# A change to a kernel

A Trainium2 kernel in Tile. Each change is traced through the code before it is run; then its result is given, and at the end why.

## The inputs

The reference program's inputs, by name, type and shape:

~~~text
x: float32 [4, 16, 16, 1024]
L0_conv_Wq: float32 [1024, 1024]
L0_conv_Wk: float32 [1024, 256]
L0_conv_Wv: float32 [1024, 256]
L0_conv_q_gamma: float32 [1024]
L0_conv_q_beta: float32 [1024]
L0_conv_q_mean: float32 [1024]
L0_conv_q_var: float32 [1024]
L0_conv_v_gamma: float32 [256]
L0_conv_v_beta: float32 [256]
L0_conv_v_mean: float32 [256]
L0_conv_v_var: float32 [256]
L0_conv_rel_pos_emb: float32 [31, 31, 256, 1]
L1_attn_W_attn: float32 [3072, 1024]
L1_attn_b_attn: float32 [3072]
L1_attn_W_proj: float32 [1024, 1024]
L1_attn_b_proj: float32 [1024]
L1_ffn_gate_w: float32 [1024, 8]
L1_ffn_gate_b: float32 [8]
L1_ffn_expert_w: float32 [8, 1024, 1024]
L1_ffn_expert_b: float32 [8, 1024]
~~~

## The kernel

This version passes the check below. Parts that the changes do not touch are left out, as marked.

~~~python
from contextlib import ExitStack
import concourse.bass as bass
import concourse.tile as tile
from concourse import mybir
from concourse.bass import ts
from concourse.masks import make_causal_mask, make_identity, make_upper_triangular
from concourse._compat import with_exitstack
F32 = mybir.dt.float32
I32 = mybir.dt.int32
AF = mybir.ActivationFunctionType
ALU = mybir.AluOpType
AX = mybir.AxisListType
PSUM = bass.MemoryType.PSUM
P = 128
C = 1024
NC = C // P
B = 4
M = 256
TOK = B * M
NT = TOK // P
HEADS0 = 4
BH = B * HEADS0
SIDE = 16
REL = 2 * SIDE - 1
BAND = 4
BANDS = ((3, 4), (2, 5), (1, 6), (0, 7))
GROUP = 32
H = 16
D = C // H
NPAIR = H // 2
E = 8
HALF = 512
BN_EPS = 0.001
EPS = 1e-5
NEG = -1e29
THRESHOLD = 0.1
Q = 4
LEFT = 96
SLOTS = 4 * P + LEFT
SHORT = (0, E - 1)
@with_exitstack
def kernel_body(
    ctx: ExitStack,
# ... lines 44 to 51 left out
    q_mean: bass.AP,
    q_var: bass.AP,
    v_gamma: bass.AP,
    v_beta: bass.AP,
    v_mean: bass.AP,
    v_var: bass.AP,
    embT: bass.AP,
    W_attnT: bass.AP,
    b_qk: bass.AP,
    b_v: bass.AP,
    W_projT: bass.AP,
    b_proj: bass.AP,
    gate_w: bass.AP,
    gate_b: bass.AP,
    expert_w: bass.AP,
    expert_b: bass.AP,
    out: bass.AP,
):
    nc = tc.nc
    def pool(stack, name, bufs=1, **kw):
# ... lines 72 to 78 stand in the diff
    def big_tile(n, name, shape=(NC, TOK)):
        return big[n].tile([P, *shape], F32, tag="big", name=name)
    def w_tile(name, *parts, home=None, queue=nc.sync):
        w = (home or wpool).tile([P, NC, HALF], F32, tag="w", name=name)
        at = 0
        for part in parts:
            n = part.shape[1]
            queue.dma_start(w[:, :, at : at + n], part.rearrange("(c p) n -> p c n", p=P))
            at += n
        return w
    def mm(name):
        return ps.tile([P, HALF], F32, tag="mm", name=name)
    def tr(name):
        return ps.tile([P, HALF], F32, tag="tr", name=name)
    def inverse_root(dst, var, eps):
        nc.vector.tensor_scalar(dst, var, eps, None, ALU.add)
        nc.scalar.activation(dst, dst, AF.Sqrt)
        nc.vector.reciprocal(dst, dst)
    ident = const.tile([P, P], F32, tag="ident", name="ident")
    make_identity(nc, ident)
    x_home = ExitStack()
    x_pool = pool(x_home, "x_pool", side="right")
    dram = ctx.enter_context(tc.tile_pool(name="dram", bufs=1, space=bass.MemoryType.DRAM))
    x_rows = dram.tile([TOK, C], F32, name="x_rows")
# ... lines 103 to 107 left out
    def normalised(row, of, mean, rstd):
        less = small.tile([P, 1], F32, tag="ln_less", name="ln_less")
        done = nc.vector.scalar_tensor_tensor(less, mean, -1.0, rstd, ALU.mult, ALU.mult)
        nc.scalar.activation(
            row.rearrange("p (f c i) -> p c f i", f=Q, c=NC),
            of.rearrange("p (c f i) -> p c f i", c=NC, f=Q),
            AF.Identity,
            bias=less,
            scale=rstd,
        )
        return done
    def quarters_of(rows, row):
        for f in range(Q):
            nc.sync.dma_start(row[ts(f, 32), :, :], rows[:, f, :].rearrange("(g j) c -> j g c", j=32))
# ... lines 122 to 127 left out
    def layer_norm(ln, t, on_pe=False):
        stats = small.tile([P, 2, 6], F32, tag="ln_stats", name=f"ln1_stats{t}")
        for j in range(2):
            nc.vector.bn_stats(stats[:, j, :], xs[t][:, ts(j, HALF)])
        mv = small.tile([P, 2], F32, tag="ln_mv", name=f"ln1_mv{t}")
        nc.vector.bn_aggr(mv, stats)
        rstd = small.tile([P, 1], F32, tag="ln_rstd", name=f"ln1_rstd{t}")
        inverse_root(rstd, mv[:, 1:2], EPS)
        if on_pe:
            less = small.tile([P, 1], F32, tag="ln_less", name=f"ln1_less{t}")
            nc.vector.scalar_tensor_tensor(less, mv[:, 0:1], -1.0, rstd, ALU.mult, ALU.mult)
            for j in range(2):
                nc.scalar.activation(ln[:, ts(j, HALF)], xs[t][:, ts(j, HALF)], AF.Identity, bias=less, scale=rstd)
            return
        normalised(ln, xs[t], mv[:, 0:1], rstd)
    def turn_by_rows(ln, t, quarters, turns):
        rows = turns.tile([P, Q, C // Q], F32, tag="rows", name=f"ln1_rows{t}")
        nc.sync.dma_start(rows.rearrange("n f c -> n (f c)"), ln)
        quarters_of(rows, quarters)
    def turn_on_pe(ln, banks):
        for j, pt in enumerate(banks):
            for c in range(4):
                nc.tensor.transpose(pt[:, ts(c, P)], ln[:, (4 * j + c) * P : (4 * j + c + 1) * P], ident)
    def turned_on_pe(dst, t, banks):
        for j, pt in enumerate(banks):
            nc.scalar.copy(dst[:, 4 * j : 4 * j + 4, ts(t, P)], pt.rearrange("p (c n) -> p c n", c=4))
    in_order, bp_home = ExitStack(), ExitStack()
    with ExitStack() as layer0:
# ... lines 156 to 163 left out
        for i, a in enumerate((v_gamma, v_beta, v_mean, v_var)):
# ... lines 165 to 168 left out
        with ExitStack() as projection:
# ... lines 170 to 174 left out
            first_root = small.tile([P, 1], F32, tag="first_root", name="first_root", bufs=1)
# ... lines 176 to 180 left out
            at = 0
            for band in (b for both in BANDS for b in both):
                rows = min(BAND, REL - BAND * band)
                nc.sync.dma_start(
                    emb[:, :, at : at + rows, :].rearrange("p c i j -> p c (i j)"),
                    embT[:, :, BAND * REL * band : (BAND * band + rows) * REL],
                )
                at += rows
            chunks = {}
            def group_means(c):
                stats = small.tile([P, B, 6], F32, tag="gn_stats", name=f"gn_stats{c}")
                mv = small.tile([P, B, 2], F32, tag="gn_mv", name=f"gn_mv{c}")
                for b in range(B):
                    nc.vector.bn_stats(stats[:, b, :], xn[:, c, ts(b, M)])
                    nc.vector.bn_aggr(mv[:, b, :], stats[:, b, :])
                pm = tr(f"gn_pm{c}")
                nc.tensor.matmul(pm[:, :B], average, mv[:, :, 0], start=True, stop=True)
                chunks[c] = mv, pm
            def group_spreads(c):
                mv, pm = chunks[c]
                mean = small.tile([P, B], F32, tag="gn_mean", name=f"gn_mean{c}")
                nc.vector.tensor_copy(mean, pm[:, :B])
                spread = small.tile([P, B], F32, tag="gn_spread", name=f"gn_spread{c}")
# ... lines 204 to 206 left out
                pv = tr(f"gn_pv{c}")
                nc.tensor.matmul(pv[:, :B], average, spread, start=True, stop=True)
                chunks[c] = mean, pv
            def group_norm(c):
                mean, pv = chunks[c]
                rstd = small.tile([P, B], F32, tag="gn_rstd", name=f"gn_rstd{c}")
                inverse_root(rstd, pv[:, :B], EPS)
                less = small.tile([P, B], F32, tag="gn_less", name=f"gn_less{c}")
                nc.vector.scalar_tensor_tensor(less, mean, -1.0, rstd, ALU.mult, ALU.mult)
                for b in range(B):
                    nc.scalar.activation(
                        xn[:, c, ts(b, M)],
                        xn[:, c, ts(b, M)],
                        AF.Identity,
                        bias=less[:, b : b + 1],
                        scale=rstd[:, b : b + 1],
# ... lines 223 to 233 left out
            def q_out(pq, kc, t, q_s=None):
                if q_s is None:
                    q_s = projw.tile([P, HALF], F32, tag="q_s", name=f"q_s{kc}_{t}", bufs=3)
                nc.vector.tensor_mul(q_s, pq, q_scale[:, ts(kc, HALF)])
                for hl in range(2):
                    rows = slice(hl * 64, hl * 64 + 64)
                    for kl in range(2):
                        (nc.gpsimd if kl == hl else nc.vector).tensor_add(
                            q0[kl * 64 : kl * 64 + 64, kc, :, :, 2 * t + hl].rearrange("p i j -> p (i j)"),
                            q_s[rows, ts(kl, M)],
                            q_shift[rows, kc * HALF + kl * M : kc * HALF + (kl + 1) * M],
                        )
            two = ps.tile([P, 2, HALF], F32, tag="sc", name="pq_two", bufs=1)
            early = [mm(f"pq0_{t}") for t in range(3)] + [two[:, 0, :], two[:, 1, :], tr("pq1_2")]
            def keep_warm(n):
                for _ in range(n):
                    nc.tensor.matmul(early[0][:, :P], average, average, start=True, stop=True)
            with tc.manual_schedule():
# ... lines 252 to 257 left out
                for c in range(NC):
                    for t, pq in enumerate(early):
# ... lines 260 to 262 left out
                        elif t == (3 if c == 0 else 2) and c + 1 < NC:
                            group_spreads(c + 1)
                            group_norm(c + 1)
                    if c == NC - 4:
                        nc.vector.tensor_scalar(var_q, var_q, BN_EPS, None, ALU.add)
                        nc.scalar.activation(var_q, var_q, AF.Sqrt)
                    elif NC - 4 < c < NC - 1:
                        n = c - (NC - 3)
                        nc.vector.reciprocal(var_q[:, ts(n, M)], var_q[:, ts(n, M)])
                nc.vector.reciprocal(var_q[:, HALF:], var_q[:, HALF:])
                batch_norms()
            for t, pq in enumerate(early):
                q_out(pq, t // 3, t % 3)
            for kc in range(2):
                pq = mm(f"pq{kc}_3")
# ... lines 278 to 292 left out
            for n in (1, 2, 3, 5, 4, 7, 6):
                for pair, ((a11, a12, a21, a22), (c11, c12, c21, c22), (s1, s2, s3, s4)) in enumerate(pairs):
# ... lines 295 to 316 left out
                    if n == 6:
                        q_out(c12, 1, 4 + 2 * pair, c12)
                        q_out(c21, 0, 5 + 2 * pair, c21)
                        q_out(c22, 1, 5 + 2 * pair, c22)
# ... lines 321 to 323 left out
                elif n == 3:
                    nc.vector.tensor_sub(b22, b22, b11)
                    nc.vector.tensor_sub(b21, b21, b22)
            w_kv = w_tile("w_kv", Wk, Wv)
            k_q = l0.tile([P, B, 2, M], F32, tag="k_q", name="k_q")
            for t in range(NT):
                b, kc = divmod(t, 2)
                pk = (tr if t % 2 else mm)(f"pk{t}")
                for c in range(NC):
                    for kl in range(2):
                        nc.tensor.matmul(
                            pk[kl * 64 : kl * 64 + 64, :M],
                            xn[:, c, ts(b, M)].rearrange("p (d r) -> p r d", r=4)[:, 2 * kc + kl, :],
                            w_kv[:, c, :M],
# ... lines 338 to 340 left out
                top = small.tile([P, 1], F32, tag="k_top", name=f"k_top{t}")
                nc.vector.tensor_reduce(top, pk[:, :M], AX.X, ALU.max, negate=True)
                k_e = projw.tile([P, M], F32, tag="k_e", name=f"k_e{t}")
                total = small.tile([P, 1], F32, tag="k_total", name=f"k_total{t}")
                nc.scalar.activation(k_e, pk[:, :M], AF.Exp, bias=top, accum_out=total)
                nc.vector.reciprocal(total, total)
                nc.vector.tensor_scalar(k_q[:, b, kc, :], k_e, total, None, ALU.mult)
        def content(b, ih):
            heads = slice(b * HEADS0, b * HEADS0 + HEADS0)
            for mh in range(2):
                pc = (tr if mh else mm)(f"pc{ih}_{b}_{mh}")
# ... lines 352 to 366 left out
        def bands(k, half, band, n, first, T):
            rows = min(BAND, REL - BAND * band)
            for i in range(n):
                ni = first + i
                start = SIDE - 1 - ni
                for mh in range(2):
                    lo = max(BAND * band - start, mh * S2)
                    hi = min(BAND * band + rows - start, mh * S2 + S2)
                    if lo < hi:
                        at = half * 64 + (lo + start - BAND * band) * SIDE
                        to = s0[(lo - mh * S2) * SIDE : (hi - mh * S2) * SIDE, mh, ni, :, :]
                        moves.append((k, ni, to, T[at : at + (hi - lo) * SIDE, i, :, :]))
# ... lines 379 to 383 left out
        for k, ((low, high), T) in enumerate(zip(BANDS, homes)):
# ... lines 385 to 391 left out
            for n0 in range(0, SIDE, group):
                pT = mm(f"pT{k}_{n0}")
                out_T = pT[:, : group * BH * n_i].rearrange("p (j i h) -> p j i h", j=group, h=BH)
                for g in range(group):
                    nj = n0 + g
                    at = SIDE - 1 - nj
                    rows = sum(both) // SIDE
                    window = tpool.tile([P, 2, rows, SIDE], F32, tag="window", name=f"window{k}_{nj}", bufs=6, padded_shape=[P, 2, S2, SIDE])
                    (nc.vector if k > 1 and nj % 2 else nc.gpsimd).tensor_copy(window, emb[:, :, S2 * k : S2 * k + rows, at : at + SIDE])
# ... lines 401 to 411 left out
            for half, band in enumerate((low, high)):
# ... lines 413 to 417 left out
        a11, a12, a21, a22 = (w_kv[:, 4 * j : 4 * j + 4, M + i * P : M + (i + 1) * P] for i in range(2) for j in range(2))
        b11, b12, b21, b22 = (xn[:, 4 * j : 4 * j + 4, ts(l, HALF)] for j in range(2) for l in range(2))
        c11, c12, c21, c22 = (v_T[:, i, ts(l, HALF)] for i in range(2) for l in range(2))
        s_w = tpool.tile([P, 3, NC // 2, P], F32, tag="s_w", name="s_w", bufs=1)
        s1, s2, s4 = (s_w[:, i, :, :] for i in range(3))
        sums_of_A(a11, a12, a21, a22, s1, s2, s4)
        def v_product(n, a, b):
            bank = (mm if n % 2 else tr)(f"pv_{n}")
# ... lines 426 to 429 left out
        nc.scalar.copy(c22, p1)
        nc.vector.tensor_copy(c21, p1)
        nc.vector.tensor_sub(b11, b12, b11)
        p2 = v_product(2, a12, b21)
        nc.vector.tensor_add(c11, p2, c22)
        nc.vector.tensor_sub(b12, b12, b22)
        p3 = v_product(3, s4, b22)
        nc.vector.tensor_add(c12, p3, c22)
# ... lines 438 to 440 left out
        nc.vector.tensor_add(c12, p5, c12)
        nc.vector.tensor_add(c22, p5, c22)
        p7 = v_product(7, a21, b12)
        nc.vector.tensor_add(c21, p7, c21)
        nc.vector.tensor_add(c22, p7, c22)
        p6 = v_product(6, s2, b22)
        for to in (c12, c21, c22):
            nc.vector.tensor_add(to, p6, to)
        p4 = v_product(4, a22, b21)
        nc.vector.tensor_add(c21, p4, c21)
        for j in range(2):
            for th in range(2):
                nc.scalar.activation(
# ... lines 454 to 456 left out
                    bias=vp[:, 1, j : j + 1],
                    scale=vp[:, 0, j : j + 1],
                )
        x_at = x_pool.tile([P, NT, C], F32, tag="x", name="x_at")
        xs = [x_at[:, t, :] for t in range(NT)]
        late = pool(x_home, "late", 2, side="right")
        tiles = [(b, nt) for nt in (1, 0) for b in range(B)]
        for b, nt in tiles:
            t = 2 * b + nt
            nc.gpsimd.dma_start(xs[t], x[ts(t, P), :])
        ln1 = big_tile(1, "ln1")
        turns = layer0.enter_context(tc.tile_pool(name="turns0", bufs=3, space=bass.MemoryType.DRAM))
        ln_rows = wpool.tile([P, 4, C], F32, tag="w", name="ln_rows")
# ... lines 470 to 472 left out
        def spread(i):
            b, nt = tiles[i]
            t = 2 * b + nt
            if i == 0:
                content(b, nt)
            if i + 1 < NT:
                content(*tiles[i + 1])
            for hp in range(2):
                py = mm(f"py{t}_{hp}")
                for hl in range(2):
                    bh = b * HEADS0 + 2 * hp + hl
                    for mh in range(2):
                        nc.tensor.matmul(
                            py[:, ts(hl, M)],
                            s0[:, mh, ts(nt, S2), :, bh].rearrange("p i j -> p (i j)"),
                            v_T[:, mh, ts(b, M)],
# ... lines 489 to 493 left out
        def turn_quarters(i):
            of, quarters = to_turn[i]
            turn(ln1[:, :, ts(of, P)], quarters)
        spare = [
            of[:, :C].rearrange("p (f c) -> p f c", f=Q)
            for of in (emb.rearrange("p c i j -> p (c i j)"), s_w.rearrange("p a c n -> p (a c n)"))
        ]
        in_order.enter_context(tc.manual_schedule())
        for i in range(NT - 1):
            t = spread(i)
            quarters = None
            if i < NT - 2:
                if i < NT - 4:
                    quarters = spare[i % 2]
                else:
                    quarters = late.tile([P, Q, C // Q], F32, tag="xg", name=f"ln1_quarters{t}")
            to_turn.append((t, quarters))
            layer_norm(ln_rows[:, i % 3, :], t, i >= NT - 2)
            if i >= 2:
                turn_quarters(i - 2)
            if i < NT - 2:
                turn_by_rows(ln_rows[:, i % 3, :], t, quarters, turns)
                if i == 3:
                    w_v = [w_tile("w_v0", W_attnT[:, 2 * C : 2 * C + HALF])]
                nc.gpsimd.tensor_add(xs[t], xs[t], bp)
                nc.gpsimd.dma_start(x_rows[ts(t, P), :], xs[t])
            else:
                nc.sync.dma_start(x_rows[ts(t, P), :], xs[t])
        t = spread(NT - 1)
        nc.sync.dma_start(x_rows[ts(t, P), :], xs[t])
        s_v = big_tile(0, "s_v", (2, 3, NC // 2, M))
# ... lines 525 to 531 stand in the diff
        v1 = [l1.tile([P, NT, M], F32, tag=f"v1_{g}", name=f"v1_{g}") for g in range(4)]
        b11, b12, b21, b22 = (ln1[:, 4 * j : 4 * j + 4, ts(l, HALF)] for j in range(2) for l in range(2))
        n_products = 0
        def product(name, stationary, moving, n, tag=None):
            nonlocal n_products
            n_products += 1
            bank = (tag or (mm if n_products % 2 else tr))(name)[:, :n]
            for c in range(NC // 2):
                nc.tensor.matmul(bank, stationary(c), moving(c), start=(c == 0), stop=(c == NC // 2 - 1))
            return bank
        def blocks_v(r):
            return [w_v[r][:, 4 * j : 4 * j + 4, ts(i, M)] for i in range(2) for j in range(2)]
        def one(r, t, n, tag=None):
            a11, a12, s3, a22 = blocks_v(r)
            s1, s2, s4 = (s_v[:, r, i, :, :] for i in range(3))
            a = (a11, a12, s4, a22, s1, s2, s3)[n - 1]
            b = {1: b11, 2: b21, 3: b22, 7: b12}[n] if n in (1, 2, 3, 7) else T[{4: 2, 5: 0, 6: 1}[n]]
            return product(f"pv{r}_{t}_{n}", lambda c: b[:, c, ts(t, P)], lambda c: a[:, c, :], M, tag)
        def homes(r, t):
            return [v1[2 * r + i][:, 4 * l + t, :] for i in range(2) for l in range(2)]
# ... lines 552 to 554 left out
        def second(r, t, bank):
            c11, c12, c21, c22 = homes(r, t)
            nc.vector.tensor_add(c11, bank, c22)
        def sums_of_B(some):
            def of(block):
                return block.rearrange("p c (u o n) -> p c u o n", o=2, n=P)[:, :, :, some, :]
            d11, d12, d21, d22, t0, t1, t2 = (of(block) for block in (b11, b12, b21, b22, *T))
# ... lines 562 to 567 left out
        def others_v(r, t):
            c11, c12, c21, c22 = homes(r, t)
            nc.vector.tensor_add(c22, one(r, t, 6), c22)
            nc.vector.tensor_add(c21, one(r, t, 7), c22)
            nc.vector.tensor_add(c12, c12, c22)
            p5 = one(r, t, 5)
            nc.vector.tensor_add(c12, p5, c12)
            nc.vector.tensor_add(c22, p5, c21)
            nc.vector.tensor_add(c21, one(r, t, 4), c21)
# ... lines 577 to 581 left out
        seconds = [first(0, 1, tr, tr), first(0, 3, mm, tr)]
        layer_norm(ln_rows[:, (NT - 1) % 3, :], t, True)
        two = ps.tile([P, 2, HALF], F32, tag="sc", name="ln_two", bufs=1)
# ... lines 585 to 587 left out
        turn_quarters(NT - 3)
        for done in seconds:
            second(*done)
        second(*first(0, 0, mm, mm))
        banks = tr("ln_pt0"), mm("ln_pt1")
        turn_on_pe(ln_rows[:, (NT - 1) % 3, :], banks)
        turned_on_pe(ln1, t, banks)
        second(*first(0, 2, tr, tr))
        x_home.close()
        sums = ExitStack()
        s_pool = pool(sums, "s_pool", 2, side="right")
        l1w = pool(attention, "l1w", 2)
        T = [s_pool.tile([P, NC // 2, HALF], F32, tag=f"T{i}", name=f"T{i}", bufs=1) for i in range(3)]
        w_v.append(w_tile("w_v1", W_attnT[:, 2 * C + HALF :]))
        in_time = (1, 3, 0, 2)
        odd, even = sums_of_B(1), sums_of_B(0)
        next(odd), next(odd), next(even)
        for t in in_time:
            nc.scalar.copy(homes(0, t)[1], one(0, t, 3))
        for t in in_time:
# ... lines 608 to 616 stand in the diff
        nc.gpsimd.tensor_sub(step_qk, bqk[:, NPAIR:], bqk[:, :NPAIR])
        in_order.close()
        for t in range(4):
            second(*first(1, t))
        for t in range(4):
# ... lines 622 to 628 stand in the diff
        def sums_qk(pair):
            S[pair] = s_pool.tile([P, 3, NC // 2, P], F32, tag="S", name=f"S_qk{pair}")
            sums_of_A(*blocks_qk(pair), *(S[pair][:, i, :, :] for i in range(3)))
# ... lines 632 to 642 stand in the diff
            a, b = {
                1: (a11, b11),
                2: (a12, b21),
                3: (s4, b22),
                4: (a22, T[2]),
                5: (s1, T[0]),
                6: (s2, T[1]),
                7: (s3, b12),
            }[n]
            of = product(f"pqk{pair}_{n}", lambda c: a[:, c, :], lambda c: b[:, c, :], HALF)
            if n == 1:
                nc.scalar.activation(c22, of, AF.Identity, bias=bqk[:, pair : pair + 1])
# ... lines 655 to 820 stand in the diff
    table = rows.rearrange("t (f c) -> (t f) c", f=Q)
    keep_pool = pool(ctx, "keep")
    gather = keep_pool.tile([P, E, NT * Q], I32, tag="gather", name="gather")
    slot = keep_pool.tile([P, E, 2, NT], F32, tag="slot", name="slot")
    add = keep_pool.tile([P, E, NT], I32, tag="add", name="add")
    most_i = keep_pool.tile([P, 1], I32, tag="most_i", name="most_i")
    lists = ps.tile([P, 2, HALF], F32, tag="sc", name="lists", bufs=1)
    weights = ExitStack()
    w_even, t_pool = pool(weights, "w_even", 2), pool(weights, "t_pool")
    def half_weights(e, r, home, name="w_e", queue=nc.sync):
        return w_tile(f"{name}{e}_{r}", expert_w[e][:, ts(r, HALF)], home=home, queue=queue)
    def expert_bias(e, home, name="w_e", tag="bias", bufs=1, queue=nc.sync):
        bias = home.tile([P, Q, C // Q], F32, tag=tag, name=f"{name}_bias{e}", bufs=bufs).rearrange("p a b -> p (a b)")
        queue.dma_start(bias, expert_b[e].partition_broadcast(P))
        return bias
    def fetch(e, k, home, name="w_e", bufs=None, slots=P):
        row = home.tile([P, Q, C // Q], F32, tag="xg", name=f"{name}_xg{e}_{k}", bufs=bufs)
        for g in range(slots // 32):
            nc.gpsimd.indirect_dma_start(
                out=row[:, g, :],
                out_offset=None,
                in_=table[: (TOK - P) * Q, :] if e in SHORT else table,
                in_offset=bass.IndirectOffsetOnAxis(ap=gather[:, e, k * Q + g : k * Q + g + 1], axis=0),
            )
        return row
    def weighted(gate, row_T, w, bias, home, name, between={}):
        y = home.tile([P, C], F32, tag="ye", name=f"{name}_ye", bufs=3)
        for j in range(2):
            pe = mm(f"{name}_pe{j}")
            for c in range(NC):
                nc.tensor.matmul(pe, row_T[:, c, :], w[j][:, c, :], start=(c == 0), stop=(c == NC - 1))
                between.get((j, c), lambda: None)()
            between.get(j, lambda: None)()
            nc.vector.tensor_add(y[:, ts(j, HALF)], pe, bias[:, ts(j, HALF)])
            nc.scalar.mul(y[:, ts(j, HALF)], y[:, ts(j, HALF)], gate())
        return y
    def add_rows(e, k, y, slots=P):
        nc.gpsimd.indirect_dma_start(
            out=out[: TOK - P, :] if e in SHORT else out,
            out_offset=bass.IndirectOffsetOnAxis(ap=add[:slots, e, k : k + 1], axis=0),
            in_=y[:slots, :],
            in_offset=None,
            compute_op=ALU.add,
        )
    def by_rows(e, tiles, w, bias, home, name):
        tiles = list(tiles)
# ... lines 867 to 873 left out
        def turned(k, row):
            row_T = home.tile([P, NC, P], F32, tag="row_T", name=f"{name}_xg_T{e}_{k}", bufs=3)
            turn(row_T, row)
            return row_T
        fetched = [fetch(e, k, home, name) for k in tiles[:2]]
        ready = [turned(tiles[0], fetched[0])]
        for n, k in enumerate(tiles):
            if n + 2 < len(tiles):
                fetched.append(fetch(e, tiles[n + 2], home, name))
            if n + 1 < len(tiles):
                ready.append(turned(tiles[n + 1], fetched[n + 1]))
            add_rows(e, k, weighted(lambda: gates(k), ready[n], w, bias, home, f"{name}{e}_{k}"))
    with ExitStack() as gating:
# ... lines 887 to 891 left out
        for g in range(Q):
# ... lines 893 to 900 left out
        nc.vector.tensor_scalar(
            from_end, token.unsqueeze(2).to_broadcast([P, NT, E]), -1.0, TOK - 1.0, ALU.mult, ALU.add
# ... lines 903 to 906 left out
        for f in range(Q):
# ... lines 908 to 910 left out
        copies = l2.tile([P, Q, Q, 32], F32, tag="copies", name="copies")
        nc.vector.memset(copies, 0.0)
        for g in range(Q):
            nc.vector.tensor_copy(
                copies[ts(g, 32), g, :, :], ident[ts(g, 32), ts(g, 32)].unsqueeze(1).to_broadcast([32, Q, 32])
            )
        before = l2.tile([P, P], F32, tag="before", name="before")
        make_upper_triangular(nc, before, diag=False)
# ... lines 919 to 923 left out
        def first_stats(t):
            half_stats[t] = small.tile([P, 2, 6], F32, tag="ln_stats", name=f"ln2_stats{t}")
            nc.vector.bn_stats(half_stats[t][:, 0, :], xs[t][:, :HALF])
        def normalise(t):
# ... lines 928 to 931 left out
            mv = small.tile([P, 2], F32, tag="ln_mv", name=f"ln2_mv{t}")
            nc.vector.bn_aggr(mv, stats)
            rstd = small.tile([P, 1], F32, tag="ln_rstd", name=f"ln2_rstd{t}")
            inverse_root(rstd, mv[:, 1:2], EPS)
            row = l2w.tile([P, C], F32, tag="ye", name=f"row{t}", bufs=3)
            if t < NT - 2:
                normalised(row, xs[t], mv[:, 0:1], rstd)
                nc.sync.dma_start(rows[ts(t, P), :], row)
                row = l2w.tile([P, Q, C // Q], F32, tag="xg", name=f"quarters{t}")
                quarters_of(rows[ts(t, P), :].rearrange("n (f c) -> n f c", f=Q), row)
            else:
                for j in range(2):
                    half = slice(j * HALF, j * HALF + HALF)
                    nc.vector.tensor_scalar(row[:, half], xs[t][:, half], mv[:, 0:1], rstd, ALU.subtract, ALU.mult)
            nc.sync.dma_start(out[ts(t, P), :], xs[t])
            return row
        def turn_rows(t, row):
            row_T = l2w.tile([P, NC, P], F32, tag="row_T", name=f"row_T{t}", bufs=3)
# ... lines 950 to 952 left out
            for j in range(2):
                pt = tr(f"row{t}_pt{j}")
# ... lines 955 to 957 left out
            by_quarter = l2w.tile([P, Q, C // Q], F32, tag="xg", name=f"by_quarter{t}")
            nc.scalar.copy(
                by_quarter.rearrange("p f (c i) -> p c f i", c=NC),
                row.rearrange("p (c f i) -> p c f i", c=NC, f=Q),
            )
            nc.sync.dma_start(rows[ts(t, P), :], by_quarter.rearrange("p f c -> p (f c)"))
            return row_T
        def gate_sums(tiles):
            n = len(tiles)
            parts = tr(f"parts{tiles[0]}")[:, : n * P]
            for i, t in enumerate(tiles):
                for c in range(NC):
                    nc.tensor.matmul(
                        parts[ts(c % Q, 32), ts(i, P)], gw[:, c, :], turned_rows[t][:, c, :], start=(c < Q), stop=(c >= Q)
                    )
            sums = l2w.tile([P, n * P], F32, tag="ye", name=f"sums{tiles[0]}", bufs=3, padded_shape=[P, C])
# ... lines 974 to 977 left out
        def gate(tiles, sums):
            n = len(tiles)
            pg = tr(f"pg{tiles[0]}")
# ... lines 981 to 983 left out
            nc.vector.tensor_copy(
                listed[:, :, :, 0], token[:, tiles[0] : tiles[0] + n].unsqueeze(2).to_broadcast([P, n, E])
            )
            weight = listed[:, :, :, 1]
            top, fix, keep = of_tiles("g_top", n), of_tiles("g_fix", n), of_tiles("g_keep", n, E)
            nc.vector.tensor_add(
                weight, pg[:, : n * E].rearrange("p (n e) -> p n e", n=n), gb.unsqueeze(1).to_broadcast([P, n, E])
            )
            nc.vector.tensor_reduce(top, weight, AX.X, ALU.max, negate=True)
            if n == 1:
                nc.scalar.activation(weight, weight, AF.Exp, bias=top)
            else:
                nc.vector.tensor_add(weight, weight, top.unsqueeze(2).to_broadcast([P, n, E]))
                nc.scalar.activation(weight, weight, AF.Exp)
            return listed, top, fix, keep
        def thresholds(listed, top, fix, keep):
            weight = listed[:, :, :, 1]
            all_of = top.unsqueeze(2).to_broadcast([P, top.shape[1], E])
            nc.vector.tensor_reduce(top, weight, AX.X, ALU.add)
            nc.vector.reciprocal(top, top)
# ... lines 1004 to 1006 left out
            nc.vector.tensor_reduce(top, weight, AX.X, ALU.add)
            nc.vector.tensor_scalar(fix, top, 0.0, None, ALU.is_equal)
            nc.vector.tensor_add(top, top, fix)
            nc.vector.reciprocal(top, top)
            nc.vector.tensor_mul(weight, weight, all_of)
            return listed, keep
        def place(tiles, listed, keep):
            n, t0 = len(tiles), tiles[0]
            for i, t in enumerate(tiles):
                nc.vector.tensor_add(kept[:, t + 1, :], kept[:, t, :], keep[:, i, :])
            pp = tr(f"pp{t0}")[:, : n * E]
# ... lines 1018 to 1022 left out
            nc.vector.tensor_scalar(slot, keep, -1.0, 1.0, ALU.mult, ALU.add)
            nc.vector.tensor_mul(slot, slot, from_end[:, t0 : t0 + n, :])
            nc.vector.tensor_add(slot, slot, pp.rearrange("p (n e) -> p n e", n=n))
            at = l2w.tile([P, 3, n, E], I32, tag="at", name=f"at{t0}", padded_shape=[P, 3, 3, E])
# ... lines 1027 to 1088 left out
        def stage(n, t):
            tiles = together[t]
# ... lines 1091 to 1136 left out
        def load_table(function):
            of = small.tile([P, 1], F32, tag="first", name="first", bufs=1)
# ... lines 1139 to 1184 left out
        w, bias, step, T, T3, A, S = {0: w0}, {0: bias0[0]}, {}, {}, {}, {}, {}
# ... lines 1186 to 1207 left out
        last = SLOTS // P
        def get(e, k):
            row[e, k] = fetch(e, k, two, bufs=3, slots=LEFT if k == last else P)
# ... lines 1211 to 1219 left out
        def row_sums(e, pair):
            S[e, pair] = two.tile([P, 3, NC // 2, P], F32, tag="S", name=f"S{e}_{pair}")
            blocks = (A[e, pair][:, i, 4 * j : 4 * j + 4, :] for i in range(2) for j in range(2))
# ... lines 1223 to 1229 left out
            p1, u2, u3, u4, u5 = (two.tile([P, HALF], F32, tag="U", name=f"U{i}_{name}", bufs=5) for i in range(5))
# ... lines 1231 to 1260 left out
        def left_over(e):
            d = e - 1
            between = {0: lambda: (fourth_sum(e), put(e, 1), get(e, 3)), 1: lambda: row_sums(e, 0)}
            get(e, 2)
            y_d, y_e = (l2w.tile([P, C], F32, tag="ye", name=f"left{e}_{i}", bufs=3) for i in range(2))
            for j in range(2):
                bank = (tr if j else mm)(f"left{e}_{j}")
                for c in range(NC):
                    a = A[d, last][:, c, :] if j == 0 or c < NC // 2 else A[d, "sum"][:, c - NC // 2, :]
                    for i in range(Q):
                        stationary, of = (a[:, ts(i, 32)], d) if i < Q - 1 else (A[e, last][:, c, 64:LEFT], e)
# ... lines 1272 to 1280 left out
            for j in range(2):
# ... lines 1282 to 1291 left out
                other = two.tile([P, HALF], F32, tag="U", name=f"other{e}_{j}", bufs=5)
# ... lines 1293 to 1299 left out
        with tc.manual_schedule():
# ... lines 1301 to 1330 left out
            for e in range(E):
# ... lines 1332 to 1335 left out
                between = {
# ... lines 1337 to 1356 left out
                if e + 1 < E:
                    bias[e + 1] = expert_bias(e + 1, l2w, tag="xg", bufs=2)
                    between = {
# ... lines 1360 to 1371 left out
                else:
                    between = {
# ... lines 1374 to 1391 left out
    with tc.If(count > SLOTS), ExitStack() as rest:
        w_rest, l3 = pool(rest, "w_rest", 4), pool(rest, "l3", 3)
        for e in range(E):
            w_e = [half_weights(e, r, w_rest, "w_r") for r in range(2)]
            tiles = range(SLOTS // P, NT - 1 if e in SHORT else NT)
# ... lines 1397 to 1399 left out
    def get(name):
        return np.asarray(inputs[name])
# ... lines 1402 to 1431 left out
def kernel(**inputs):
# ... lines 1433 to 1437 left out
    for name, a in _laid_out(inputs).items():
        a = np.ascontiguousarray(a)
        arrays[f"in_{name}_dram"] = a
        args.append(nc.dram_tensor(f"in_{name}_dram", a.shape, mybir.dt.from_np(a.dtype), kind="ExternalInput").ap())
    args.append(nc.dram_tensor("out_0_dram", (TOK, C), F32, kind="ExternalOutput").ap())
# ... lines 1443 to 1446 left out
~~~

## The check

Each version is built for the chip and then run in the instruction-level simulator with its race detector on. The run must end, and the outputs must be finite and agree with the reference within bounds. A version can fail by a data race, a semaphore race, a deadlock, NaN or inf, wrong values, a read of memory that it has not written, or a refusal by the build. The simulator fills memory that was never written with NaN and refuses most reads of bytes that still belong to an earlier tile. Tile gives a tile its slot at its first write; tiles of one tag take their slots in the order in which the code first writes them, while other ready work may be reordered; a deadlock over slots is found when the kernel is built.

## Change 1, to the kernel above

~~~diff
--- before.py
+++ after.py
@@ -72,7 +72,13 @@
         return stack.enter_context(tc.tile_pool(name=name, bufs=bufs, reuse_waits="tile", **kw))
     const = pool(ctx, "const")
     small = pool(ctx, "small", 4)
-    ps = ctx.enter_context(tc.tile_pool(name="ps", bufs=3, space=PSUM))
+    bank_home = ctx.enter_context(ExitStack())
+    ps = None
+    def share_banks(name, each):
+        nonlocal ps
+        bank_home.close()
+        ps = bank_home.enter_context(tc.tile_pool(name=name, bufs=each, reuse_waits="tile", space=PSUM))
+    share_banks("ps", 3)
     right, left = (ctx.enter_context(ExitStack()) for _ in range(2))
     big = [pool(right, "big0", side="right"), pool(left, "big1")]
     wpool = pool(right, "wpool", 2, side="right")
@@ -525,7 +531,7 @@
     with ExitStack() as attention:
         l1 = pool(attention, "l1")
         turns = attention.enter_context(tc.tile_pool(name="turns", bufs=3, space=bass.MemoryType.DRAM))
-        mask = l1.tile([P, 3, P], F32, tag="mask", name="mask")
+        mask = l1.tile([P, P], F32, tag="mask", name="mask")
         bqk = l1.tile([P, 2 * NPAIR], F32, tag="bqk", name="bqk")
         step_qk = l1.tile([P, NPAIR], F32, tag="step_qk", name="step_qk")
         bv = l1.tile([P, NPAIR], F32, tag="bv", name="bv")
@@ -608,9 +614,7 @@
             others_v(0, t)
             if t == 1:
                 next(even)
-        nc.gpsimd.memset(mask[:, 1, :], 0.0)
-        make_causal_mask(nc, mask[:, 0, :], NEG)
-        make_causal_mask(nc, mask[:, 2, :], NEG)
+        make_causal_mask(nc, mask, NEG)
         nc.gpsimd.dma_start(bqk, b_qk)
         nc.gpsimd.dma_start(bv, b_v.rearrange("(n p) -> p n", p=P))
         sums_v(1, nc.gpsimd)
@@ -622,7 +626,10 @@
             nc.scalar.copy(homes(1, t)[1], one(1, t, 3))
         for t in range(4):
             others_v(1, t)
-        w_qk, qk, S, U = {}, {}, {}, {}
+        w_qk, qk, S = {}, {}, {}
+        def load_qk(g):
+            w_qk[g] = w_tile(f"w_qk{g}", W_attnT[:, ts(g, M)], W_attnT[:, C + g * M : C + (g + 1) * M])
+        load_qk(0)
         def blocks_qk(pair):
             g, at = pair // 2, (pair % 2) * P
             return [w_qk[g][:, 4 * j : 4 * j + 4, i * M + at : i * M + at + P] for i in range(2) for j in range(2)]
@@ -632,11 +639,8 @@
         def project_qk(pair, n):
             g = pair // 2
             if n == 1:
-                if pair % 2 == 0:
-                    w_qk[g] = w_tile(f"w_qk{g}", W_attnT[:, ts(g, M)], W_attnT[:, C + g * M : C + (g + 1) * M])
                 qk[pair] = l1w.tile([P, 2, TOK], F32, tag="qk", name=f"qk{pair}")
-                if pair not in S:
-                    sums_qk(pair)
+                sums_qk(pair)
             a11, a12, s3, a22 = blocks_qk(pair)
             s1, s2, s4 = (S[pair][:, i, :, :] for i in range(3))
             c11, c12, c21, c22 = (qk[pair][:, i, ts(l, HALF)] for i in range(2) for l in range(2))
@@ -655,166 +659,163 @@
             elif n == 2:
                 nc.vector.tensor_add(c11, of, c22)
             elif n == 6:
+                nc.vector.tensor_add(c12, of, c22)
+            elif n == 7:
+                nc.vector.scalar_tensor_tensor(c22, of, step_qk[:, pair : pair + 1], c12, ALU.add, ALU.add)
+            elif n == 4:
+                nc.vector.tensor_add(c21, of, c22)
+            elif n == 5:
+                nc.vector.tensor_add(c12, of, c12)
                 nc.vector.tensor_add(c22, of, c22)
-            elif n == 7:
-                nc.vector.scalar_tensor_tensor(c12, of, step_qk[:, pair : pair + 1], c22, ALU.add, ALU.add)
-            elif n == 4:
-                nc.vector.tensor_add(c21, of, c12)
-            elif n == 5:
-                U[pair] = l1w.tile([P, HALF], F32, tag="U", name=f"U_qk{pair}", bufs=1)
-                nc.vector.tensor_add(U[pair], of, c22)
-                nc.vector.tensor_add(c22, of, c12)
             else:
-                nc.vector.tensor_add(c12, of, U[pair])
-        def scores(pair, b):
-            psc = ps.tile([P, 2, HALF], F32, tag="sc", name=f"sc{pair}_{b}", bufs=1)
-            for qt in (1, 0):
-                for h in range(2):
-                    part = slice(h * D, h * D + D)
-                    nc.tensor.matmul(
-                        psc[:, h, qt * P : qt * P + (qt + 1) * P],
-                        qk[pair][part, 0, b * M + qt * P : b * M + (qt + 1) * P],
-                        qk[pair][part, 1, b * M : b * M + (qt + 1) * P],
-                        start=True,
-                        stop=True,
-                    )
-            s = l1w.tile([P, 2, 3 * P], F32, tag="s", name=f"s{pair}_{b}", bufs=1)
-            by_quarter = l1w.tile([P, Q, 6, 32], F32, tag="s_q", name=f"s_q{pair}_{b}")
-            def blocks(h, qt):
-                return by_quarter[:, :, 3 * h + qt : 3 * h + 1 + 2 * qt, :].rearrange("p f b i -> p b f i")
-            nc.vector.scalar_tensor_tensor(
-                s,
-                psc[:, :, : 3 * P],
-                1.0 / D**0.5,
-                mask.rearrange("p a b -> p (a b)").unsqueeze(1).to_broadcast([P, 2, 3 * P]),
-                ALU.mult,
-                ALU.add,
-            )
-            top = small.tile([P, 2, 2], F32, tag="top", name=f"top{pair}_{b}")
-            total = small.tile([P, 2, 2], F32, tag="total", name=f"total{pair}_{b}")
+                nc.vector.tensor_add(c12, of, c12)
+        def scores(d):
+            psc = ps.tile([P, 4, HALF], F32, tag="sc", name=f"sc{d}", bufs=1)
+            for k, (pair, b) in enumerate(doubles[d]):
+                for qt in (1, 0):
+                    for h in range(2):
+                        part = slice(h * D, h * D + D)
+                        nc.tensor.matmul(
+                            psc[:, 2 * k + h, qt * P : qt * P + (qt + 1) * P],
+                            qk[pair][part, 0, b * M + qt * P : b * M + (qt + 1) * P],
+                            qk[pair][part, 1, b * M : b * M + (qt + 1) * P],
+                            start=True,
+                            stop=True,
+                        )
+            by_quarter = l1w.tile([P, Q, 12, 32], F32, tag="s_q", name=f"s_q{d}", bufs=1)
+            def blocks(k, qt):
+                return by_quarter[:, :, 3 * k + qt : 3 * k + 1 + 2 * qt, :].rearrange("p f b i -> p b f i")
+            last = psc.rearrange("p k (t n) -> p k t n", t=2)[:, :, :, :P]
+            nc.vector.tensor_add(last, last, mask.unsqueeze(1).unsqueeze(1).to_broadcast([P, 4, 2, P]))
+            top = small.tile([P, 2, 4], F32, tag="top", name=f"top{d}")
+            total = small.tile([P, 2, 4], F32, tag="total", name=f"total{d}")
             for qt in range(2):
                 cols = slice(qt * P, qt * P + (qt + 1) * P)
-                nc.vector.tensor_reduce(top[:, qt, :], s[:, :, cols], AX.X, ALU.max, negate=True)
-                for h in range(2):
+                nc.vector.tensor_reduce(top[:, qt, :], psc[:, :, cols], AX.X, ALU.max, negate=True)
+            nc.vector.tensor_scalar(top, top, 1.0 / D**0.5, None, ALU.mult)
+            for k in range(4):
+                for qt in range(2):
+                    cols = slice(qt * P, qt * P + (qt + 1) * P)
                     nc.scalar.activation(
-                        blocks(h, qt),
-                        s[:, h, cols].rearrange("p (b f i) -> p b f i", f=Q, i=32),
+                        blocks(k, qt),
+                        psc[:, k, cols].rearrange("p (b f i) -> p b f i", f=Q, i=32),
                         AF.Exp,
-                        bias=top[:, qt, h : h + 1],
-                        accum_out=total[:, qt, h : h + 1],
+                        bias=top[:, qt, k : k + 1],
+                        scale=1.0 / D**0.5,
+                        accum_out=total[:, qt, k : k + 1],
                     )
             return blocks, total, by_quarter
-        def scored(pair, b, blocks, total, by_quarter):
+        def scored(d, blocks, total, by_quarter):
             nc.vector.reciprocal(total, total)
-            for h in range(2):
+            for k in range(4):
                 for qt in range(2):
                     nc.gpsimd.tensor_mul(
-                        blocks(h, qt),
-                        blocks(h, qt),
-                        total[:, qt, h : h + 1].unsqueeze(2).unsqueeze(3).to_broadcast([P, 1 + qt, Q, 32]),
+                        blocks(k, qt),
+                        blocks(k, qt),
+                        total[:, qt, k : k + 1].unsqueeze(2).unsqueeze(3).to_broadcast([P, 1 + qt, Q, 32]),
                     )
-            rows = turns.tile([P, Q, 6 * 32], F32, tag="rows", name=f"s_rows{pair}_{b}")
+            rows = turns.tile([P, Q, 12 * 32], F32, tag="rows", name=f"s_rows{d}")
             nc.sync.dma_start(rows.rearrange("q f r -> q (f r)"), by_quarter.rearrange("p f b i -> p (f b i)"))
-            s_rows = l1w.tile([P, Q, 6 * 32], F32, tag="s_rows", name=f"s_rows{pair}_{b}")
+            s_rows = l1w.tile([P, Q, 12 * 32], F32, tag="s_rows", name=f"s_rows{d}", bufs=1)
             for f in range(Q):
                 nc.sync.dma_start(s_rows[ts(f, 32), :, :], rows[:, f, :].rearrange("(g j) r -> j g r", j=32))
             return s_rows
-        def turned(pair, b, s_rows):
-            s_T = l1w.tile([P, 2, 3 * P], F32, tag="s_T", name=f"s_T{pair}_{b}", bufs=1)
+        def turned(d, s_rows):
+            s_T = l1w.tile([P, 4, 3 * P], F32, tag="s_T", name=f"s_T{d}", bufs=1)
             nc.vector.transpose(
-                s_T.rearrange("p h (b g j) -> p g (h b) j", b=3, g=Q),
+                s_T.rearrange("p k (b g j) -> p g (k b) j", b=3, g=Q),
                 s_rows.rearrange("p g (b i) -> p g b i", i=32),
             )
             return s_T
-        def values(pair, b, s_T):
-            g, off = pair // 2, (pair % 2) * P
-            pa = mm(f"pa{pair}_{b}")
-            for kt in range(2):
-                for h in range(2):
-                    nc.tensor.matmul(
-                        pa[h * D : h * D + D, kt * P : M],
-                        v1[g][:, 2 * b + kt, off + h * D : off + (h + 1) * D],
-                        s_T[:, h, 2 * kt * P : (kt + 2) * P],
-                        start=(kt == 0),
-                        stop=(kt == 1),
-                    )
-            nc.vector.tensor_scalar(y_T[:, pair, ts(b, M)], pa[:, :M], bv[:, pair : pair + 1], None, ALU.add)
+        def values(d, s_T):
+            pa = mm(f"pa{d}").rearrange("p (k n) -> p k n", k=2)
+            for k, (pair, b) in enumerate(doubles[d]):
+                g, off = pair // 2, (pair % 2) * P
+                for kt in range(2):
+                    for h in range(2):
+                        nc.tensor.matmul(
+                            pa[h * D : h * D + D, k, kt * P :],
+                            v1[g][:, 2 * b + kt, off + h * D : off + (h + 1) * D],
+                            s_T[:, 2 * k + h, 2 * kt * P : (kt + 2) * P],
+                            start=(kt == 0),
+                            stop=(kt == 1),
+                        )
+            (pair, b), (other, _) = doubles[d]
+            if pair == other:
+                nc.vector.tensor_scalar(
+                    y_T[:, pair, b * M : (b + 2) * M],
+                    pa.rearrange("p k n -> p (k n)"),
+                    bv[:, pair : pair + 1],
+                    None,
+                    ALU.add,
+                )
+            else:
+                for k, (pair, b) in enumerate(doubles[d]):
+                    nc.vector.tensor_scalar(y_T[:, pair, ts(b, M)], pa[:, k, :], bv[:, pair : pair + 1], None, ALU.add)
         y_T = big_tile(0, "y_T")
         w_p = []
-        def project_out(t, j, between={}):
-            po = mm(f"po{t}_{j}")
+        def project_out(t, j, between={}, in_turn=False):
+            po = (tr if in_turn and j == t % 2 else mm)(f"po{t}_{j}")
             for c in range(NC):
                 nc.tensor.matmul(po, y_T[:, c, ts(t, P)], w_p[j][:, c, :], start=(c == 0), stop=(c == NC - 1))
                 between.get(c, lambda: None)()
             nc.vector.tensor_add(xs[t][:, ts(j, HALF)], xs[t][:, ts(j, HALF)], po)
-        order = (1, 2, 6, 7, 4, 5, 3)
-        steps = [(pair, b) for pair in range(NPAIR - 2) for b in range(B)]
-        steps += [(pair, b) for b in range(B) for pair in (NPAIR - 2, NPAIR - 1)]
-        units = {}
-        for i in range(0, 4 * (NPAIR - 2), 4):
-            for n, at in zip(order, (0, 0, 1, 1, 2, 2, 3)):
-                units.setdefault(i + at, []).append((i // 4 + 1, n))
-        lag, written = 3, 21
-        for n in order:
+        pairs_in_turn = NPAIR - 2
+        doubles = [((pair, b), (pair, b + 1)) for pair in range(pairs_in_turn) for b in (0, 2)]
+        doubles += [((NPAIR - 2, b), (NPAIR - 1, b)) for b in range(B)]
+        units = {2 * pair - 2: ([(pair, n) for n in (1, 2, 6, 7)], []) for pair in range(1, NPAIR - 1)}
+        units |= {2 * pair - 1: ([(pair, n) for n in (4, 5, 3)], []) for pair in range(1, NPAIR - 2)}
+        units |= {
+            11: ([(6, 4)], [(7, 1), (7, 2), (7, 6)]),
+            12: ([(7, 7), (7, 4), (6, 5)], [(6, 3)]),
+            13: ([(7, 5)], [(7, 3)]),
+        }
+        outs = {14: ((0, 0), (1, 0)), 15: ((2, 0), (0, 1)), 16: ((1, 1), (2, 1)), 17: ((3, 0),)}
+        lag = 2
+        for n in (1, 2, 6, 7, 4, 5, 3):
             project_qk(0, n)
+        share_banks("ps_pairs", 2)
         soft, turned_s = {}, {}
-        for i in range(written):
-            for unit in units.get(i, ()):
-                project_qk(*unit)
-            if i >= lag:
-                values(*steps[i - lag], turned_s.pop(i - lag))
-            made = scores(*steps[i])
-            if i + 1 >= lag:
-                turned_s[i + 1 - lag] = turned(*steps[i + 1 - lag], soft.pop(i + 1 - lag))
-            soft[i] = scored(*steps[i], *made)
-        units = {
-            21: ([(6, 6), (6, 7)], []),
-            22: ([(6, 4)], []),
-            23: ([(6, 5)], [(7, 1)]),
-            24: ([(7, 2)], [(7, 6)]),
-            25: ([(7, 7), (7, 4)], []),
-            26: ([(6, 3)], [(7, 5)]),
-            27: ([(7, 3)], []),
-        }
-        out_at = {28: (0, 0), 29: (1, 0), 30: (2, 0), 31: (0, 1), 32: (1, 1), 33: (2, 1), 34: (3, 0)}
         with tc.manual_schedule():
-            for i in range(written, len(steps) + lag):
-                if i == written:
+            for d in range(len(doubles) + lag):
+                if d % 4 == 0 and d < 12:
+                    load_qk(d // 4 + 1)
+                elif d == 12:
                     w_p.append(w_tile("w_p0", W_projT[:, :HALF]))
-                if i == 28:
+                elif d == 14:
                     w_p.append(w_tile("w_p1", W_projT[:, HALF:]))
                     sums.close()
                     x_pool = pool(x_home, "xb", side="right")
                     xs = [x_pool.tile([P, C], F32, tag=f"x{t}", name=f"xb{t}") for t in range(NT)]
                     bp = pool(bp_home, "bp", side="right").tile([P, C], F32, tag="bp", name="bp")
                     nc.gpsimd.dma_start(bp, b_proj.partition_broadcast(P))
-                if 28 <= i < 32:
-                    for t in range(2 * (i - 28), 2 * (i - 28) + 2):
+                if 14 <= d < 16:
+                    for t in range(4 * (d - 14), 4 * (d - 14) + 4):
                         nc.gpsimd.dma_start(xs[t], x_rows[ts(t, P), :])
-                if 32 <= i < 34:
-                    b, nt = tiles[NT - 34 + i]
+                if 16 <= d:
+                    b, nt = tiles[NT - 18 + d]
                     t = 2 * b + nt
                     nc.gpsimd.tensor_add(xs[t], xs[t], bp)
-                s_T = turned_s.pop(i - lag)
-                ahead, behind = units.get(i, ((), ()))
-                for unit in ahead:
-                    project_qk(*unit)
                 def values_and_scores():
-                    values(*steps[i - lag], s_T)
-                    return scores(*steps[i]) if i < len(steps) else None
-                made = []
-                if i in out_at:
-                    project_out(*out_at[i], {NC - 2: lambda: made.append(values_and_scores())})
+                    if d >= lag:
+                        values(d - lag, turned_s.pop(d - lag))
+                    made = scores(d) if d < len(doubles) else None
+                    if 0 < d <= len(doubles):
+                        turned_s[d - 1] = turned(d - 1, soft.pop(d - 1))
+                    if made:
+                        soft[d] = scored(d, *made)
+                ahead, behind = units.get(d, ((), ()))
+                for pair, n in ahead:
+                    project_qk(pair, n)
+                if d in outs:
+                    project_out(*outs[d][0], {NC - 3: values_and_scores}, True)
+                    for out_of in outs[d][1:]:
+                        project_out(*out_of, {}, True)
                 else:
-                    made.append(values_and_scores())
-                for unit in behind:
-                    project_qk(*unit)
-                if i + 1 - lag < len(steps):
-                    turned_s[i + 1 - lag] = turned(*steps[i + 1 - lag], soft.pop(i + 1 - lag))
-                if made[0]:
-                    soft[i] = scored(*steps[i], *made[0])
-                if i == 22:
-                    sums_qk(7)
+                    values_and_scores()
+                for pair, n in behind:
+                    project_qk(pair, n)
+        share_banks("ps_rest", 3)
         bp_home.close()
     left.close()
     rows = dram.tile([TOK, C], F32, name="rows")
~~~

### Trace

1. Hunks in order.
 - `share_banks` wraps the PSUM pool in `bank_home` and rebinds `ps`; it starts with 3 buffers.
 - `mask` shrinks from [P,3,P] to [P,P]; the memset and one mask build go.
 - `load_qk` takes the `w_qk` loads out of `project_qk`; `U` goes.
 - The updates for products 6, 7 and 5 change their homes.
 - `scores`, `scored`, `turned` and `values` handle two (pair, b) steps; `sc` becomes four banks, and `s_q`, `s_rows` and `s_T` double with one slot each.
 - The schedule becomes 18 trips of `d` under `manual_schedule`, with `share_banks("ps_pairs", 2)` before it and `share_banks("ps_rest", 3)` after.

2. PSUM count. `ps`: mm 3 + tr 3 + sc 2 = 8 banks. `ps_pairs`: 2 + 2 + 4 = 8. `ps_rest`: 3 + 3 + 2 = 8, `lists` being the [P,2,HALF] tile. The Trainium skill gives eight banks of 2 KiB, so each set fits exactly, provided the old pool goes first: `bank_home.close()` precedes `enter_context`. `mm` and `tr` read `ps` from the enclosing scope, and `nonlocal ps` rebinds that variable. Does any tile of the old pool live past a swap? Product banks are evacuated inside `project_qk`, and `po` and `pa` inside their own functions. None of the printed lines holds one across. Closing PSUM with later SBUF pools still open resembles `x_home.close()` with `dram` open; an order rule tied to PSUM is not visible in the code.

3. SBUF count. `l1w` before: qk 16384 + U 2048 + s 3072 + s_q 6144 + s_rows 6144 + s_T 3072 = 36864 bytes. After: 16384 + 3 × 6144 = 34816. `mask` drops by 1024. `top` and `total` go from 16 to 32 bytes, inside the 32-byte padding. Space shrinks.

4. Product algebra. n=1: c22 = p1 + bq. n=2: c11 = p2 + c22. n=6: c12 = p6 + c22, the old U2. n=7: c22 = p7 + step + c12, the old U3. n=4: c21 = p4 + c22. n=5: c12 = U2 + p5, then c22 = U3 + p5. n=3: c12 = p3 + c12. The old code gave c12 = p3 + p5 + U2, c22 = p5 + U3, c21 = p4 + U3. These are equal. It requires 4 before 5, checked next. Each add has one PSUM operand.

5. Unit schedule. Keys 0,2,...,10 hold products 1,2,6,7 of pairs 1..6; keys 1,...,9 hold 4,5,3 of pairs 1..5. At 11: (6,4), then behind (7,1),(7,2),(7,6). At 12: (7,7),(7,4),(6,5), behind (6,3). At 13: (7,5), behind (7,3). Product 4 precedes 5 in both late pairs.
 Does `scores(12)` meet an unfinished half? `doubles[12]` is ((6,0),(7,0)), tokens 0..255, which lie in c11 and c21; these are final after (6,4) and (7,4). `scores(13)` has b=1, the same half. `scores(14)` has b=2 and needs c12, c22: finished by (6,3) at 12 and (7,5),(7,3) at 13. A middle pair, 3, is complete at d=5 and first scored at d=6.

6. Slots of `qk` (two). qk2 is written at d=2 over qk0, last read by `scores(1)`. qk6 at d=10 is over qk4, last read at d=9. qk7 is over qk5, which `scores(11)` reads; (7,1) stands in the `behind` list, after `values_and_scores()`. `S` has two slots: S7 at d=11 goes over S5, last used at d=9.

7. Slots of `w` (two). The sequence is w_v0, w_v1, w_qk0, w_qk1, w_qk2, w_qk3, w_p0, w_p1. `load_qk(0)` follows all `others_v(1, t)` and overwrites w_v0. d=0 loads w_qk1 over w_v1, whose readers are earlier. d=4 puts w_qk2 over w_qk0 (pair 1 done at d=1). d=8 puts w_qk3 over w_qk1 (pair 3 done at d=5). d=12 puts w_p0 over w_qk2 (pair 5 done at d=9). d=14 puts w_p1 over w_qk3, last read by (7,4) at d=12. First readers are pair 2 at d=2, pair 4 at 6, pair 6 at 10, so each load comes first. All waits in the fixed order point backward.

8. Single-slot rings. Order in a trip: `values(d-2)`, `scores(d)`, `turned(d-1)`, `scored(d)`. s_T(d-1) is written after `values(d-2)` read the old one. s_rows(d) is loaded after `turned(d-1)` read the old one. s_q(d) follows the DMA issued in `scored(d-1)`, and psc(d) follows the exps of d-1. No instruction needs a later one. Ends: d=1 makes turned_s[0], d=2 pops it; d=16 makes turned_s[15], d=17 pops it.

9. Mask and softmax. Scores for qt=0 occupy columns 0..127, for qt=1 columns 128..383. `last` splits each 512 columns into two of 256 and takes the first 128: 0..127 and 256..383. These are the diagonal blocks; both are written by matmuls. The add has one PSUM input and an SBUF mask, fp32 output, three free dims; the passing `tensor_mul` on `blocks` already has three unmergeable ones. Is the scale consistent? `top` is -max, multiplied by 1/8, and exp uses scale 1/8: exp((x-max)/8). Masked entries reach about -1.25e28 and give 0. Columns 384..511 are never read.
 Bank conflicts: all exps need the scaled `top`, which needs both reductions, so ScalarE starts on `psc` after VectorE has finished. Tile orders these through the tile's accesses.

10. Turn indices. `blocks(k, qt)` covers 3k for qt=0 and 3k+1..3k+2 for qt=1; k=3 ends at 12. The DRAM row is 4 × 384 = 1536 elements on both sides. In `s_T`, k has step 384 = 3 × 128, so `(k b)` merges to 12 blocks, matching `s_rows`. `values` reads columns 0..255 for kt=0 and 256..383 for kt=1.

11. Two groups in bank `pa`. For k=0, kt=0 opens and kt=1 closes both head groups. Then k=1 with start=True clears the bits of the whole bank in those quadrants. The Trainium skill (PSUM) says only bits are cleared, not data, and k=0 has no further accumulation. Loop `k` is outermost, so nothing is lost. Had kt been outermost it would have failed.

12. Output projection. At d=14 `po` for t=0 runs c=0..5, then the callback at NC-3 = 5 runs `values(12)`, which writes y_T chunks 6 and 7 for b=0, then c=6,7 read them. Chunks 0..5 are complete after `values(11)` at d=13. At d=15, t=2 needs b=1, from `values(13)` in the callback. d=17, t=3, uses an mm bank while `pa15` takes the other. The seven projections equal the old seven. `sums.close()` at d=14 follows the last T and S readers at 13; xs tiles 0..3 load at 14 and 4..7 at 15. The bp adds hit tiles[6] and tiles[7], as before.

13. Leftovers. `make_causal_mask(nc, mask, NEG)` gets a tile instead of a slice, as `make_identity` does. Whether left-out lines still use `steps` or `order` cannot be seen.

14. Weighing. No fault was found. The riskiest new access is the callback write of y_T chunks 6 and 7 amid a running projection, closed by `{NC - 3: values_and_scores}`; next is the shared `pa` bank, closed by its outer `k` loop. The residual risk is the PSUM pool swap and builder checks. The forecast is a pass.

Verdict before the run: it passes the check (chance of passing: 86 in 100).

### Result

The version passed the check.

## Why change 1 passed

A near version read memory that it had not written, or went out of bounds:

~~~text
RuntimeError: Attempt to read data for sbuf tensor y_T_2242 (id: 219) accessed memory that's potentially conflicting with
  - s0_892 (line 86, id: 100)
~~~

From that version to this one:

~~~diff
--- before.py
+++ after.py
@@ -809,5 +809,5 @@
                     project_qk(pair, n)
                 if d in outs:
-                    project_out(*outs[d][0], {NC - 2: values_and_scores}, True)
+                    project_out(*outs[d][0], {NC - 3: values_and_scores}, True)
                     for out_of in outs[d][1:]:
                         project_out(*out_of, {}, True)
~~~

The tightest place is the first output projection. `doubles` pairs (6, b) with (7, b), so `values(12)` writes both chunk 6 and chunk 7 of `y_T` for b=0. It runs inside `project_out` for t=0, j=0 at d=14.

`between.get(c, lambda: None)()` stands after the matmul of chunk c. With `{NC - 3: values_and_scores}` the callback comes after c=5, so both chunks are written before c=6 and c=7 read them. The order in which the code is written decides this, together with the check's refusal of bytes that belong to an earlier tile.

The near version's `NC - 2` puts the callback after c=6. That matmul then reads columns 0..127 of chunk 6 before any write. The message names `y_T` and `s0`, but not the instruction; the c=6 matmul at d=14 is the likely reader. The sizes fit: `s_v` holds 24576 bytes per partition and chunk 6 of `y_T` starts at byte 24576, so an older tile, `s0`, is named there.

The old kernel could use `NC - 2`. At i=28, `values` handled step 25, (7, 0), while (6, 0) had been written a trip earlier, so only chunk 7 was missing.

The bank shared in `pa` also holds: `k` is the outer loop, and a later start clears bits, not data, as the PSUM page says.

The trace in hindsight. Step 12 decided it: it ran c=0..5, then the callback, then c=6 and 7, and step 14 named that access as the riskiest. Recounted, 36864 and 34816 bytes, eight banks per pool set, and the trips d=11 to d=17 all agree with the code. The result settles for the build and simulator the doubt of step 2 about closing and reopening the PSUM pool, and that of step 14 about builder checks. Step 13 left open whether unseen lines use `steps` or `order`; this run met no such failure. Step 2 partly rested on left-out lines for tiles held across a swap. The pass settles nothing about the chip.

To carry over. When a change batches several writers into one callback inside an accumulation loop, recount which chunks the callback now writes, and check that it runs before the first matmul that reads any of them.
